# A change to a kernel

A Trainium2 kernel in raw Bass. Each change is traced through the code before it is run; then its result is given, and at the end why.

## The inputs

From the reference program:

~~~python
kernel_name = 'mk_audio_tower_d1_tok_audfeat1024_r4_a0508b'
~~~

The reference program's inputs, by name, type and shape:

~~~text
x: float32 [64, 125, 256]
L0_tok_Wd: float32 [512, 512]
L0_tok_bd: float32 [512]
L0_tok_Wp: float32 [256, 512]
L0_tok_bp: float32 [256]
L0_tok_gamma: float32 [256]
L0_tok_beta: float32 [256]
L0_attn_Wq: float32 [256, 256]
L0_attn_Wk: float32 [256, 256]
L0_attn_Wv: float32 [256, 256]
L0_attn_Wo: float32 [256, 256]
L0_attn_W_down_kv: float32 [256, 64]
L0_attn_W_up_k: float32 [64, 256]
L0_attn_W_up_v: float32 [64, 256]
L0_ffn_W1: float32 [4, 256, 1024]
L0_ffn_b1: float32 [4, 1024]
L0_ffn_W2: float32 [4, 1024, 256]
L0_ffn_b2: float32 [4, 256]
L0_ffn_Wu: float32 [256, 1]
L0_ffn_bu: float32 [1]
~~~

## The kernel

This version passes the check below. Parts that the changes do not touch are left out, as marked.

~~~python
from contextlib import ExitStack
import concourse.bass as bass
from concourse import mybir
F32 = mybir.dt.float32
F32R = mybir.dt.float32r
ALU = mybir.AluOpType
ACT = mybir.ActivationFunctionType
AX = mybir.AxisListType
P = 128
CLIPS, FRAMES, D = 64, 125, 256
S = FRAMES // 2
HALF = 64
TILES = CLIPS // 2
ROWS = 2 * S
F2D = 2 * D
HEADS, DH, LAT = 16, 16, 64
QUADS, HPQ = 4, 4
FF, EXPERTS = 1024, 4
KD, KF, KT = D // P, F2D // P, FF // P
CHUNKS, TPC = 8, TILES // 8
CW = TPC * ROWS
LN_EPS = 1e-5
CLAMP = 10000.0
SCALE_INV = 16.0
LAST_LAG = 4
PEELED = 3
WCOLS = KD * FF
PREP = 2 * WCOLS // CHUNKS
def build(nc, x, Wd, bd, Wp, bp, gamma, beta, Wq, Wk, Wv, Wo, Wdown, Wupk, Wupv,
          W1, b1, W2, b2, Wu, bu, c_ident, c_decay, c_headmask, c_gate, out):
    ctx = ExitStack()
    with ctx:
        def sem(name):
            return ctx.enter_context(nc.semaphore(name))
        def sb(name, shape, dt=F32, stack=None):
            return (stack or ctx).enter_context(nc.sbuf_tensor(name, shape, dt))
# ... lines 37 to 39 left out
        we_hi = [sb("we_hi0", [P, 2 * WCOLS], F32R)]
        we_lo = [sb("we_lo0", [P, 2 * WCOLS], F32R)]
        ident = sb("ident_sb", [P, P])
# ... lines 43 to 50 left out
        neg_bu = sb("neg_bu", [P, 1])
# ... lines 52 to 54 left out
        psum = ctx.enter_context(nc.psum_tensor("psum", [P, 8, 512], F32))
        scratch = resid[:, :, :].rearrange("p t d -> p (t d)")
        used = [0]
        def stage(cols):
            used[0] += cols
            return scratch[:, used[0] - cols:used[0]]
        wd_raw = stage(KF * F2D).rearrange("p (a b) -> p a b", a=KF)
        wp_raw = stage(KD * F2D).rearrange("p (a b) -> p a b", a=KD)
        wk_raw = stage(KD * D)
        wv_raw = stage(KD * D)
        wkv = stage(KD * D).rearrange("p (a b) -> p a b", a=KD)
        wkvT = stage(KD * D).rearrange("p (a b) -> p a b", a=KD)
        wdown = stage(KD * LAT).rearrange("p (a b) -> p a b", a=KD)
        b1_raw = stage(P)
        we_raw0 = stage(WCOLS)
        bias_raw = stage(F2D + D)
# ... lines 71 to 76 left out
        wq = sb("wq", [P, KD, D], stack=pa)
        wo = sb("wo", [P, KD, D], stack=pa)
        wkvd = sb("wkvd", [P, KD, LAT], stack=pa)
        wup = sb("wup", [LAT, 2 * D], stack=pa)
        bias2 = sb("bias2", [P, F2D + D], F32R, pa)
# ... lines 82 to 85 left out
        decay = sb("decay", [P, S], stack=pa)
# ... lines 87 to 91 left out
        ha_hi = sb("ha_hi", [P, 2 * TPC, HALF], F32R, pa)
        ha_lo = sb("ha_lo", [P, 2 * TPC, HALF], F32R, pa)
# ... lines 94 to 98 left out
        h0_stats = sb("h0_stats", [P, 6], stack=pa)
        h0_mv = sb("h0_mv", [P, 2], stack=pa)
# ... lines 101 to 103 left out
        h1_mv = sb("h1_mv", [P, 2], stack=pa)
        h1_ve = sb("h1_ve", [P, 1], stack=pa)
        h1_rstd = sb("h1_rstd", [P, 1], stack=pa)
# ... lines 107 to 111 left out
        k_exp = sb("k_exp", [P, QUADS, HPQ, S], stack=pa)
# ... lines 113 to 120 left out
        xn2 = sb("xn2", [P, D], stack=pa)
# ... lines 122 to 130 left out
        bk_f, bk_y, bk_s, bk_h, bk_x, bk_o = (0, 5, 6), 1, 3, 5, 6, 7
# ... lines 132 to 137 left out
        ps_sc_h = ps_sc.rearrange("p b (h k) -> p b h k", k=S)
# ... lines 139 to 145 left out
        ps_k = psum[:, bk_s + 1, 0:KD * P].rearrange("p (m c) -> p m c", m=KD)
        ps_pv = psum[:, bk_o, :].rearrange("p (h b e d) -> p h b e d", h=HEADS // 2, b=2, e=2)
        ps_e = psum[:, bk_y:bk_y + 2, :].rearrange("p b (j d) -> p (b j) d", j=2)
        ld_tok, ld_att, ld_small, ld_b1, ld_up = (sem(s) for s in ("ld_tok", "ld_att", "ld_small", "ld_b1", "ld_up"))
        ld_bias, ld_we0, ld_we = sem("ld_bias"), sem("ld_we0"), sem("ld_we")
        zeroed, wkv_sum, setup_pe, setup_hi, setup_lo = (sem(s) for s in ("zeroed", "wkv_sum", "setup_pe", "setup_hi", "setup_lo"))
        bias_h, bias_done, we0_hi, we0_lo = sem("bias_h"), sem("bias_done"), sem("we0_hi"), sem("we0_lo")
# ... lines 153 to 156 left out
        y_normed, y_scaled, h0_ok = sem("y_normed"), sem("y_scaled"), sem("h0_ok")
        h0_st_ok, h0_mv_ok, h0_ve_ok, h0_rstd_ok = sem("h0_st_ok"), sem("h0_mv_ok"), sem("h0_ve_ok"), sem("h0_rstd_ok")
# ... lines 159 to 161 left out
        sc_sum, sc_clipped, sc_decayed, max_ok, sc_shifted = (sem(s) for s in ("sc_sum", "sc_clipped", "sc_decayed", "max_ok", "sc_shifted"))
        probs_ok, sum_ok, inv_ok, p_turned, pT_ok = (sem(s) for s in ("probs_ok", "sum_ok", "inv_ok", "p_turned", "pT_ok"))
        pv_sum, o_ok, o_turned, oT_ok, at_sum = (sem(s) for s in ("pv_sum", "o_ok", "o_turned", "oT_ok", "at_sum"))
        h1_ok, h1_st_ok, h1_mv_ok, h1_ve_ok, h1_rstd_ok = (sem(s) for s in ("h1_ok", "h1_st_ok", "h1_mv_ok", "h1_ve_ok", "h1_rstd_ok"))
        xn2_ok, xn2_turned, x2_hi_ok, x2_lo_ok, logit_ok = (sem(s) for s in ("xn2_ok", "xn2_turned", "x2_hi_ok", "x2_lo_ok", "logit_ok"))
        g_exp, g_step, w_ok = sem("g_exp"), sem("g_step"), sem("w_ok")
        f1_sum, h_ok, h_hi_ok, h_lo_ok, f2_sum = (sem(s) for s in ("f1_sum", "h_ok", "h_hi_ok", "h_lo_ok", "f2_sum"))
        h_pad, y_added, b2_added = sem("h_pad"), sem("y_added"), sem("b2_added")
        we_hi_ok, we_lo_ok, stored = sem("we_hi_ok"), sem("we_lo_ok"), sem("stored")
        N_SPLIT = KF + KF // 2
        N_SMALL = 9
        def runs(n, lag):
            return not isinstance(n, int) or 0 <= n - lag < TILES
        def wait(eng, s, n, more=0, each=1):
            if isinstance(n, int):
                count = min(n + more, TILES) * each
                if count > 0:
                    eng.wait_ge(s, count)
            else:
                eng.wait_ge(s, (n + more) * each)
        def tile_rows(t):
            return resid[:, bass.ds(t, 1), :].rearrange("p t d -> p (t d)")
        def clips_of(bank):
            return psum[:, bank, 0:CW].rearrange("p (b t) -> p b t", t=S)
        def steps(eng, step):
            for m in range(PEELED):
                for j in range(TPC):
                    step(m, j, TPC * m + j)
            with eng.Fori(PEELED, CHUNKS) as m:
                for j in range(TPC):
                    step(m, j, m * TPC + j)
            for j in range(LAST_LAG):
                step(CHUNKS, j, TILES + j)
        def ffn_in_window(m):
            return not isinstance(m, int) or m >= 2
        def older(m, age):
            return not isinstance(m, int) or m >= age
        def chunks(eng, chunk):
            chunk(0, CHUNKS - 1)
            for e in range(1, EXPERTS):
                chunk(e, 0)
                with eng.Fori(1, CHUNKS) as c:
                    chunk(e, c)
        block = ctx.enter_context(nc.Block())
        @block.sync
        def _(sp):
            for t in range(2):
                sp.dma_start(wd_raw[:, 2 * t:2 * t + 2, :], Wd.rearrange("(a p) f -> p a f", p=P)[:, 2 * t:2 * t + 2, :]).then_inc(ld_tok, 16)
            sp.dma_start(ident[:, :], c_ident).then_inc(ld_small, 16)
            sp.dma_start(wp_raw, Wp.rearrange("(a p) f -> p a f", p=P)).then_inc(ld_tok, 16)
            sp.wait_ge(zeroed, 1)
            def load_x(n):
                if not runs(n, 0):
                    return
                wait(sp, x_turned, n)
                for half in range(2):
                    rows = x[bass.ds(2 * n + half, 1), 0:2 * S, :].rearrange("a (t j) d -> (a t) (j d)", j=2)
                    for a, b in ((0, 48), (48, S)):
                        sp.dma_start(x_sb[HALF * half + a:HALF * half + b, :], rows[a:b, :]).then_inc(x_loaded, 16)
            load_x(0)
            for row in (0, 32):
                sp.dma_start(bias_raw[row:row + 1, 0:F2D], bd.rearrange("(a d) -> a d", a=1)).then_inc(ld_bias, 16)
                sp.dma_start(bias_raw[row:row + 1, F2D:], bp.rearrange("(a d) -> a d", a=1)).then_inc(ld_bias, 16)
            for src, dst in ((Wk, wk_raw), (Wv, wv_raw), (Wdown, wdown), (Wq, wq), (Wo, wo)):
                d = dst if len(dst.shape) == 3 else dst.rearrange("p (a b) -> p a b", a=KD)
                sp.dma_start(d[:, :, :], src.rearrange("(a p) f -> p a f", p=P)).then_inc(ld_att, 16)
            sp.dma_start(wup[:, 0:D], Wupk).then_inc(ld_up, 16)
            sp.dma_start(wup[:, D:], Wupv).then_inc(ld_up, 16)
            sp.dma_start(b1_raw[0:EXPERTS * KT, :], b1.rearrange("e (f p) -> (e f) p", p=P)).then_inc(ld_b1, 16)
            sp.dma_start(gamma_b[:, :], gamma.partition_broadcast(P)).then_inc(ld_small, 16)
            sp.dma_start(beta_b[:, :], beta.partition_broadcast(P)).then_inc(ld_small, 16)
            sp.dma_start(wu_b[:, :], Wu.rearrange("d o -> (d o)").partition_broadcast(P)).then_inc(ld_small, 16)
            sp.dma_start(neg_bu[:, :], bu.partition_broadcast(P)).then_inc(ld_small, 16)
            sp.dma_start(decay[:, :], c_decay).then_inc(ld_small, 16)
            sp.dma_start(headmask[:, :], c_headmask).then_inc(ld_small, 16)
            sp.dma_start(gate[:, :], c_gate).then_inc(ld_small, 16)
            sp.dma_start(b2_b[:, :, :].rearrange("p e d -> p (e d)"), b2.rearrange("e d -> (e d)").partition_broadcast(P)).then_inc(ld_small, 16)
            sp.dma_start(we_raw0.rearrange("p (k f) -> p k f", k=KD), W1[0].rearrange("(k p) f -> p k f", p=P)).then_inc(ld_we0, 16)
            def step(m, j, n):
                if isinstance(n, int) and n == 0:
                    return
                load_x(n)
                if isinstance(n, int) and n == 1:
                    sp.wait_ge(we0_lo, 1)
                    sp.dma_start(we_raw0.rearrange("p (k f) -> p k f", k=KT), W2[0].rearrange("(k p) f -> p k f", p=P)).then_inc(ld_we0, 16)
            steps(sp, step)
            sp.wait_ge(y_sum, TILES)
            for e in range(1, EXPERTS):
                if e > 1:
                    sp.wait_ge(we_lo_ok, CHUNKS * (e - 1))
                sp.dma_start(we_raw[:, 0:WCOLS].rearrange("p (k f) -> p k f", k=KD), W1[e].rearrange("(k p) f -> p k f", p=P)).then_inc(ld_we, 16)
                sp.dma_start(we_raw[:, WCOLS:].rearrange("p (k f) -> p k f", k=KT), W2[e].rearrange("(k p) f -> p k f", p=P)).then_inc(ld_we, 16)
            with sp.Fori(0, CHUNKS) as c:
                sp.wait_ge(y_added, c * TPC + TPC * ((EXPERTS - 1) * CHUNKS + 1))
                sp.wait_ge(b2_added, c * TPC + TPC * ((EXPERTS - 1) * CHUNKS + 1))
                for half in range(2):
                    for j in range(TPC):
                        o = out[bass.ds(2 * TPC * c + (2 * j + half), 1), :, :].rearrange("a t d -> (a t) d")
                        r = resid[:, bass.ds(TPC * c + j, 1), :].rearrange("p t d -> p (t d)")
                        for a, b in ((0, 48), (48, S)):
                            sp.dma_start(o[a:b, :], r[HALF * half + a:HALF * half + b, :]).then_inc(stored, 16)
            sp.wait_ge(stored, 16 * 4 * TILES)
        @block.gpsimd
        def _(pool):
            nc.gpsimd.memset(x_sb[:, :], 0.0).then_inc(zeroed, 1)
            nc.gpsimd.memset(bias2[:, :].bitcast(F32), 0.0).then_inc(zeroed, 1)
            nc.gpsimd.memset(ones[:, :].bitcast(F32), 1.0).then_inc(zeroed, 1)
            nc.gpsimd.memset(neg_half[:, :], -0.5).then_inc(zeroed, 1)
            nc.gpsimd.memset(eps[:, :], LN_EPS).then_inc(zeroed, 1)
            nc.gpsimd.memset(probs[:, :, :], 0.0).then_inc(zeroed, 1)
            nc.gpsimd.memset(q_bd[:, :, :], 0.0).then_inc(zeroed, 1)
            nc.gpsimd.memset(v_bd[:, :, :, :, :], 0.0).then_inc(zeroed, 1)
            for ha in (ha_hi, ha_lo):
                nc.gpsimd.memset(ha[:, :, S:].bitcast(F32), 0.0).then_inc(h_pad, 1)
            pool.wait_ge(ld_small, N_SMALL * 16)
            def rstd(n, mv, mv_ok, ve, ve_ok, r, r_ok):
                wait(pool, mv_ok, n, 1)
                nc.gpsimd.tensor_tensor(ve[:, :], mv[:, 1:2], eps[:, :], ALU.add).then_inc(ve_ok, 1)
                wait(pool, ve_ok, n, 1)
                nc.gpsimd.tensor_tensor(r[:, :], ve[:, :], neg_half[:, :], ALU.pow).then_inc(r_ok, 1)
            def pause():
                nc.gpsimd.tensor_tensor(tick[:, :], eps[:, :], eps[:, :], ALU.add)
            def step(m, j, n):
                if runs(n, 1):
                    h = tile_rows(n - 1)
                    wait(pool, y_normed, n - 1, 1)
                    pause()
                    nc.gpsimd.tensor_tensor(h, h, gamma_b[:, :], ALU.mult).then_inc(y_scaled, 1)
                    wait(pool, y_scaled, n - 1, 1)
                    pause()
                    nc.gpsimd.tensor_tensor(h, h, beta_b[:, :], ALU.add).then_inc(h0_ok, 1)
                if runs(n, 4):
                    rstd(n - 4, h1_mv, h1_mv_ok, h1_ve, h1_ve_ok, h1_rstd, h1_rstd_ok)
                if runs(n, 1):
                    rstd(n - 1, h0_mv, h0_mv_ok, h0_ve, h0_ve_ok, h0_rstd, h0_rstd_ok)
                if runs(n, 0):
                    rstd(n, y_mv, y_mv_ok, y_ve, y_ve_ok, y_rstd, y_rstd_ok)
                if runs(n, 1):
                    wait(pool, k_cp_ok, n - 1, 1)
                    wait(pool, sc_sum, n - 1)
                    nc.gpsimd.tensor_tensor(
                        k_exp[:, :, :, :],
                        k_cp[:, :, :].unsqueeze(2).broadcast_to([P, QUADS, HPQ, S]),
                        headmask[:, :].unsqueeze(1).unsqueeze(3).broadcast_to([P, QUADS, HPQ, S]),
                        ALU.mult).then_inc(k_exp_ok, 1)
                if isinstance(n, int) and n < 2:
                    part = slice(n * WCOLS, (n + 1) * WCOLS)
                    pool.wait_ge(we0_hi, n + 1)
                    nc.gpsimd.tensor_tensor(we_lo[0][:, part], we_raw0, we_hi[0][:, part].bitcast(F32),
                                            ALU.subtract).then_inc(we0_lo, 1)
            steps(pool, step)
            pool.wait_ge(at_sum, TILES)
            for h in (h_hi, h_lo):
                nc.gpsimd.memset(h[:, :, :, S:].bitcast(F32), 0.0).then_inc(h_pad, 1)
            for e in range(1, EXPERTS):
                with pool.Fori(0, CHUNKS) as c:
                    part = bass.ds(PREP * c, PREP)
                    pool.wait_ge(we_hi_ok, c + (CHUNKS * (e - 1) + 1))
                    nc.gpsimd.tensor_tensor(we_lo[e % 2][:, part], we_raw[:, part],
                                            we_hi[e % 2][:, part].bitcast(F32), ALU.subtract).then_inc(we_lo_ok, 1)
        @block.scalar
        def _(act):
# ... lines 324 to 338 left out
            def hidden_relu(e, g, f, bank):
                act.wait_ge(f1_sum, g * KT + (f + 1))
                nc.scalar.activation(psum[:, bank, 0:CW], psum[:, bank, 0:CW], ACT.Relu,
                                     bias=b1T[:, e * KT + f:e * KT + f + 1]).then_inc(h_ok, 1)
            def hidden_hi(g, f, bank, hi, used):
                act.wait_ge(h_ok, g * KT + (f + 1))
                if not isinstance(used, int) or used > 0:
                    act.wait_ge(f2_sum, used)
                nc.scalar.activation(hi[:, :, 0:S], clips_of(bank), ACT.Copy).then_inc(h_hi_ok, 1)
            def gate_exp(c):
                act.wait_ge(logit_ok, c * TPC + TPC)
                nc.scalar.activation(u_exp[:, :], logit[:, :], ACT.Exp, bias=neg_bu[:, 0:1], scale=-1.0).then_inc(g_exp, 1)
            def step(m, j, n):
# ... lines 352 to 369 left out
                    wait(act, hid_turned, n)
                    nc.scalar.activation(hid[:, :], ps_h, ACT.Tanh).then_inc(hid_ok, 1)
                if ffn_in_window(m):
                    hidden_relu(0, m - 2, 2 * j + 1, bk_f[0])
                if runs(n, 4):
                    wait(act, xn2_turned, n - 4, 1)
                    nc.scalar.activation(
                        x2_hi[:, :, bass.ds(ROWS * (n - 4), ROWS)].rearrange("p k (b t) -> p k b t", b=2),
                        ps_x2T.rearrange("p (k b t) -> p k b t", k=KD, b=2)[:, :, :, 0:S], ACT.Copy).then_inc(x2_hi_ok, 1)
                if ffn_in_window(m):
                    hidden_hi(m - 2, 2 * j + 1, bk_f[0], ha_hi, (m - 2) * KT + (2 * j + 1))
                if runs(n, 2):
                    wait(act, sc_shifted, n - 2, 1)
                    nc.scalar.activation(probs[:, :, 0:S], probs[:, :, 0:S], ACT.Exp).then_inc(probs_ok, 1)
                if runs(n, 0):
                    wait(act, hid_turned, n, 1)
                    nc.scalar.activation(xT_hi[:, :, :], ps_hT, ACT.Copy).then_inc(hidT_hi_ok, 1)
                if runs(n, 2):
                    wait(act, v_sum, n - 2, 1)
# ... lines 389 to 422 left out
                                q_bd[HALF * clip:HALF * (clip + 1), odd::2, HALF * clip:HALF * (clip + 1)],
                                ps_q[HALF * odd:HALF * (odd + 1), :, HALF * clip:HALF * (clip + 1)], ACT.Copy)
                    last.then_inc(q_ok, 1)
                if isinstance(n, int) and n < 2:
                    act.wait_ge(ld_we0, 16 * (n + 1))
                    nc.scalar.activation(we_hi[0][:, n * WCOLS:(n + 1) * WCOLS], we_raw0, ACT.Copy).then_inc(we0_hi, 1)
            steps(act, step)
            gate_exp(CHUNKS - 1)
            act.wait_ge(at_sum, TILES)
            act.wait_ge(xn2_turned, TILES)
            act.wait_ge(g_exp, CHUNKS)
            act.wait_ge(w_ok, CHUNKS)
            def split_next(e, c):
                part = bass.ds(PREP * c, PREP)
                act.wait_ge(ld_we, 32 * (e + 1))
                if e:
                    act.wait_ge(f2_sum, KT * CHUNKS * e)
                nc.scalar.activation(we_hi[(e + 1) % 2][:, part], we_raw[:, part], ACT.Copy).then_inc(we_hi_ok, 1)
            def chunk(e, c):
                g = c + CHUNKS * e
                for f in range(KT):
                    bank = bk_f[f % 3]
                    hidden_relu(e, g, f, bank)
                    hidden_hi(g, f, bank, h_hi[:, f % 4, :, :], g * KT + (f - 3) if f >= 4 or e else 0)
                    if e == 0:
                        split_next(0, f)
                    if f == KT - 3 and 0 < e < EXPERTS - 1:
                        split_next(e, c)
            chunks(act, chunk)
        @block.vector
        def _(dve):
            for k in range(N_SPLIT):
# ... lines 455 to 457 left out
                else:
                    two = slice(2 * (k - KF), 2 * (k - KF) + 2)
                    dst = wpT_lo[:, two, :].rearrange("p a d -> p (a d)")
                    hi = wpT_hi[:, two, :].rearrange("p a d -> p (a d)")
                nc.vector.tensor_tensor(dst, psum[:, k, :], hi.bitcast(F32), ALU.subtract).then_inc(setup_lo, 1)
            dve.wait_ge(ld_att, 5 * 16)
            nc.vector.tensor_tensor(wkv[:, :, :].rearrange("p a b -> p (a b)"), wk_raw, wv_raw, ALU.add).then_inc(wkv_sum, 1)
            dve.wait_ge(zeroed, 8)
            dve.wait_ge(ld_bias, 64)
            hi32 = bias2[32:33, :]
            bias_lo = k_exp[:, :, :, :].rearrange("p c h k -> p (c h k)")[32:33, 0:F2D + D]
            nc.vector.tensor_copy(hi32, bias_raw[32:33, :]).then_inc(bias_done, 1)
            dve.wait_ge(bias_done, 1)
            nc.vector.tensor_tensor(bias_lo, bias_raw[32:33, :], hi32.bitcast(F32), ALU.subtract).then_inc(bias_done, 1)
            dve.wait_ge(bias_done, 2)
            nc.vector.tensor_copy(hi32, bias_lo).then_inc(bias_done, 1)
            dve.wait_ge(ld_small, N_SMALL * 16)
            nc.vector.tensor_scalar(neg_bu[:, :], neg_bu[:, :], -1.0, None, ALU.mult).then_inc(g_step, 1)
            def hidden_lo(g, f, bank, hi, lo):
                dve.wait_ge(h_hi_ok, g * KT + (f + 1))
                nc.vector.tensor_tensor(lo[:, :, 0:S], clips_of(bank), hi[:, :, 0:S].bitcast(F32), ALU.subtract).then_inc(h_lo_ok, 1)
            def weight(e, t):
                return w_gate[:, e, :][:, bass.ds(t, 1)]
            def add_output(e, c, g):
                dve.wait_ge(b2_added, g * TPC + TPC)
                dve.wait_ge(f2_sum, g * KT + KT)
                for j in range(TPC):
                    t = tile_rows(c * TPC + j)
                    nc.vector.scalar_tensor_tensor(out=t, in0=ps_e[:, j, :], scalar=weight(e, c * TPC + j), in1=t,
                                                   op0=ALU.mult, op1=ALU.add).then_inc(y_added, 1)
            def add_bias(e, t, g):
                if not isinstance(g, int) or g > 0:
                    dve.wait_ge(y_added, g * TPC)
                nc.vector.scalar_tensor_tensor(out=tile_rows(t), in0=b2_b[:, e, :], scalar=weight(e, t), in1=tile_rows(t),
                                               op0=ALU.mult, op1=ALU.add).then_inc(b2_added, 1)
            def gate_weights(c):
# ... lines 494 to 498 left out
                for e in range(EXPERTS):
                    last = nc.vector.tensor_scalar(w_step[:, e, :], u[:, :], gate[:, e:e + 1],
                                                   gate[:, EXPERTS + e:EXPERTS + e + 1], ALU.is_gt, ALU.mult)
                last.then_inc(g_step, 1)
                dve.wait_ge(g_step, c * 3 + 4)
                nc.vector.tensor_tensor(w_gate[:, :, bass.ds(c * TPC, TPC)], w_step[:, :, :],
                                        u[:, :].unsqueeze(1).broadcast_to([P, EXPERTS, TPC]), ALU.mult).then_inc(w_ok, 1)
            def step(m, j, n):
                if runs(n, 1):
                    wait(dve, y_rstd_ok, n - 1, 1)
                    if isinstance(n, int) and n == 1:
                        dve.wait_ge(setup_hi, N_SPLIT + 3)
                        dve.wait_ge(setup_pe, N_SPLIT + 2)
                    nc.vector.tensor_scalar(tile_rows(n - 1), ps_y, y_mv[:, 0:1], y_rstd[:, 0:1],
                                            ALU.subtract, ALU.mult).then_inc(y_normed, 1)
                if j == 0 and older(m, 3):
                    add_output(0, m - 3, m - 3)
# ... lines 516 to 525 left out
                if runs(n, 4):
                    nc.vector.bn_aggr(h1_mv[:, :], h1_stats[:, :]).then_inc(h1_mv_ok, 1)
                if runs(n, 2):
                    wait(dve, sc_sum, n - 2, 1)
                    nc.vector.tensor_scalar(ps_sc, ps_sc, -CLAMP * SCALE_INV, CLAMP * SCALE_INV,
                                            ALU.max, ALU.min).then_inc(sc_clipped, 1)
                if runs(n, 1):
                    wait(dve, h0_ok, n - 1, 1)
                if runs(n, 2):
                    wait(dve, sc_clipped, n - 2, 1)
                    nc.vector.tensor_tensor(ps_sc_h, ps_sc_h,
                                            decay[:, :].unsqueeze(1).unsqueeze(1).broadcast_to([P, 2, 2 * HPQ, S]),
                                            ALU.mult).then_inc(sc_decayed, 1)
                if runs(n, 1):
                    nc.vector.bn_stats(h0_stats[:, :], tile_rows(n - 1)).then_inc(h0_st_ok, 1)
                    wait(dve, h0_st_ok, n - 1, 1)
                if runs(n, 4):
                    wait(dve, h1_rstd_ok, n - 4, 1)
                    wait(dve, xn2_turned, n - 4)
                    nc.vector.tensor_scalar(xn2[:, :], tile_rows(n - 4), h1_mv[:, 0:1], h1_rstd[:, 0:1],
                                            ALU.subtract, ALU.mult).then_inc(xn2_ok, 1)
                if runs(n, 1):
                    nc.vector.bn_aggr(h0_mv[:, :], h0_stats[:, :]).then_inc(h0_mv_ok, 1)
                if runs(n, 2):
                    wait(dve, sc_decayed, n - 2, 1)
                    nc.vector.tensor_reduce(row_max[:, :].rearrange("p (b h) -> p b h", b=2), ps_sc_h, AX.X, ALU.max).then_inc(max_ok, 1)
                    wait(dve, max_ok, n - 2, 1)
                    wait(dve, p_turned, n - 2)
                    nc.vector.tensor_tensor(
                        probs[:, :, 0:S].rearrange("p (b h) k -> p b h k", b=2), ps_sc_h,
                        row_max[:, :].rearrange("p (b h) -> p b h", b=2).unsqueeze(3).broadcast_to([P, 2, 2 * HPQ, S]),
                        ALU.subtract).then_inc(sc_shifted, 1)
                if ffn_in_window(m):
                    hidden_lo(m - 2, 2 * j + 1, bk_f[0], ha_hi, ha_lo)
                if runs(n, 4):
                    wait(dve, x2_hi_ok, n - 4, 1)
                    cols = bass.ds(ROWS * (n - 4), ROWS)
                    nc.vector.tensor_tensor(
                        x2_lo[:, :, cols].rearrange("p k (b t) -> p k b t", b=2),
                        ps_x2T.rearrange("p (k b t) -> p k b t", k=KD, b=2)[:, :, :, 0:S],
                        x2_hi[:, :, cols].rearrange("p k (b t) -> p k b t", b=2).bitcast(F32),
                        ALU.subtract).then_inc(x2_lo_ok, 1)
                if runs(n, 3):
                    wait(dve, pv_sum, n - 3, 1)
# ... lines 570 to 617 left out
            def chunk(e, c):
                g = c + CHUNKS * e
                if e and isinstance(c, int):
                    add_output(e - 1, CHUNKS - 1, g - 1)
                else:
                    add_output(e, c - 1, g - 1)
                for f in range(KT):
                    hidden_lo(g, f, bk_f[f % 3], h_hi[:, f % 4, :, :], h_lo[:, f % 4, :, :])
                    if f >= TPC:
                        add_bias(e, c * TPC + (f - TPC), g)
            chunks(dve, chunk)
            add_output(EXPERTS - 1, CHUNKS - 1, CHUNKS * EXPERTS - 1)
        @block.tensor
        def _(pe):
            pe.wait_ge(ld_tok, 3 * 16)
            pe.wait_ge(ld_small, N_SMALL * 16)
            for k in range(KF):
                for g in range(KF):
                    last = nc.tensor.transpose(psum[:, k, g * P:(g + 1) * P], wd_raw[:, g, k * P:(k + 1) * P], ident[:, :])
                last.then_inc(setup_pe, 1)
            for k2 in range(KF // 2):
                for i in range(2):
                    for d in range(KD):
                        k = 2 * k2 + i
# ... lines 642 to 644 left out
            pe.wait_ge(wkv_sum, 1)
            pe.wait_ge(ld_b1, 16)
            for j in range(KD):
                for i in range(KD):
                    nc.tensor.transpose(psum[:, 6, (KD * j + i) * P:(KD * j + i + 1) * P], wkv[:, i, j * P:(j + 1) * P], ident[:, :])
            nb = EXPERTS * KT
            nc.tensor.transpose(psum[:, 7, 0:nb], b1_raw[0:nb, :], ident[0:nb, 0:nb]).then_inc(setup_pe, 1)
            pe.wait_ge(setup_hi, N_SPLIT + 2)
            for i in range(KD):
                for j in range(KD):
                    last = nc.tensor.matmul(psum[:, 7, 128 + i * LAT:128 + (i + 1) * LAT], wkvT[:, j, i * P:(i + 1) * P],
                                            wdown[:, j, :], start=(j == 0), stop=(j == KD - 1))
            last.then_inc(setup_pe, 1)
            pe.wait_ge(setup_lo, N_SPLIT)
            pe.wait_ge(setup_hi, N_SPLIT + 3)
            pe.wait_ge(bias_h, 1)
            pe.wait_ge(bias_done, 3)
            pe.wait_ge(ld_up, 32)
            def split_product(dst, lhs_hi, lhs_lo, rhs_hi, rhs_lo, first, last):
                nc.tensor.matmul(dst, lhs_hi, rhs_hi, start=first, stop=False)
                nc.tensor.matmul(dst, lhs_hi, rhs_lo, start=False, stop=False)
                return nc.tensor.matmul(dst, lhs_lo, rhs_hi, start=False, stop=last)
            def first_layer(e, g, c, f, bank, free):
                if not isinstance(free, int) or free > 0:
                    pe.wait_ge(h_lo_ok, free)
                w_hi = we_hi[e % 2][:, 0:WCOLS].rearrange("p (k f) -> p k f", k=KD)
                w_lo = we_lo[e % 2][:, 0:WCOLS].rearrange("p (k f) -> p k f", k=KD)
                cols, feats = bass.ds(c * CW, CW), slice(f * P, (f + 1) * P)
                for k in range(KD):
                    last = split_product(psum[:, bank, 0:CW], w_hi[:, k, feats], w_lo[:, k, feats],
                                         x2_hi[:, k, cols], x2_lo[:, k, cols], k == 0, k == KD - 1)
                last.then_inc(f1_sum, 1)
            def rows_of(h, j):
                return h[:, 2 * j:2 * j + 2, :].rearrange("p b t -> p (b t)")
            def second_layer(e, g, f, hi, lo):
                pe.wait_ge(h_lo_ok, g * KT + (f + 1))
                if f == 0 and (not isinstance(g, int) or g > 0):
                    pe.wait_ge(y_added, g * TPC)
                w_hi = we_hi[e % 2][:, WCOLS:].rearrange("p (k d) -> p k d", k=KT)
                w_lo = we_lo[e % 2][:, WCOLS:].rearrange("p (k d) -> p k d", k=KT)
                for j in range(TPC):
                    last = split_product(ps_e[:, j, :], rows_of(hi, j), rows_of(lo, j), w_hi[:, f, :], w_lo[:, f, :],
                                         f == 0 and j % 2 == 0, f == KT - 1 and j % 2 == 1)
                last.then_inc(f2_sum, 1)
            def step(m, j, n):
                ffn, g = ffn_in_window(m), m - 2
                if runs(n, 3):
                    wait(pe, probs_ok, n - 3, 1)
                    wait(pe, lat_ok, n - 2, 1)
                    wait(pe, v_ok, n - 3, 1)
# ... lines 695 to 717 left out
                if runs(n, 0):
                    wait(pe, xT_lo_ok, n, 1)
                    wait(pe, y_normed, n)
                    nc.tensor.matmul(ps_h, ones[:, :], bias2[:, 0:F2D], start=True, stop=False)
                    for k in range(KF):
                        last = split_product(ps_h, xT_hi[:, k, :], xT_lo[:, k, :], wdT_hi[:, k, :], wdT_lo[:, k, :],
                                             False, k == KF - 1)
                    last.then_inc(hid_sum, 1)
                if ffn:
                    first_layer(0, g, g, 2 * j + 1, bk_f[0], g * KT + (2 * j + 1))
                if runs(n, 4):
                    wait(pe, xn2_ok, n - 4, 1)
                    if runs(n, 0):
                        wait(pe, xT_lo_ok, n, 1)
                    for k in range(KD):
                        last = nc.tensor.transpose(ps_x2T[:, k * P:(k + 1) * P], xn2[:, k * P:(k + 1) * P], ident[:, :])
                    last.then_inc(xn2_turned, 1)
                if ffn:
                    second_layer(0, g, 2 * j, ha_hi, ha_lo)
                if runs(n, 3):
                    wait(pe, pT_ok, n - 3, 1)
# ... lines 739 to 796 left out
                                                    start=(k == 0), stop=(k == KD - 1))
                    last.then_inc(q_sum, 1)
                if isinstance(m, int) and m == 1 and j == TPC - 1:
                    pe.wait_ge(we0_lo, 2)
                    pe.wait_ge(h_pad, 2)
            steps(pe, step)
            pe.wait_ge(h1_ok, TILES)
            pe.wait_ge(x2_lo_ok, TILES)
            pe.wait_ge(y_normed, TILES)
            pe.wait_ge(h_pad, 4)
            def chunk(e, c):
                g = c + CHUNKS * e
                if e:
                    pe.wait_ge(we_lo_ok, CHUNKS * e)
                for f in range(3):
                    first_layer(e, g, c, f, bk_f[f], g * KT)
                for f in range(KT):
                    second_layer(e, g, f, h_hi[:, f % 4, :, :], h_lo[:, f % 4, :, :])
                    if f + 3 < KT:
                        first_layer(e, g, c, f + 3, bk_f[f % 3], g * KT + (f + 1))
            chunks(pe, chunk)
_INS = ['x', 'L0_tok_Wd', 'L0_tok_bd', 'L0_tok_Wp', 'L0_tok_bp', 'L0_tok_gamma', 'L0_tok_beta', 'L0_attn_Wq',
        'L0_attn_Wk', 'L0_attn_Wv', 'L0_attn_Wo', 'L0_attn_W_down_kv', 'L0_attn_W_up_k', 'L0_attn_W_up_v',
        'L0_ffn_W1', 'L0_ffn_b1', 'L0_ffn_W2', 'L0_ffn_b2', 'L0_ffn_Wu', 'L0_ffn_bu']
_OUT = (CLIPS, S, D)
def constants():
    import numpy as np
    row = np.arange(P) % HALF
    decay = np.exp(np.float32(-0.01 * 0.01) * np.abs(row[:, None] - np.arange(S)[None, :]).astype(np.float32))
    headmask = (row[:, None] // DH == np.arange(HPQ)[None, :]).astype(np.float32)
    step = (np.arange(EXPERTS)[None, :] - row[:, None]) % EXPERTS + 1
    gate = np.concatenate([np.where(step == 1, -1.0, (step - 1) / EXPERTS), 1.0 / step], axis=1)
    return {"c_ident": np.eye(P, dtype=np.float32), "c_decay": (decay / np.float32(SCALE_INV)).astype(np.float32),
            "c_headmask": headmask, "c_gate": gate.astype(np.float32)}
def kernel(**inputs):
# ... lines 832 to 838 left out
    for name in _INS + list(tables):
        a = _np.ascontiguousarray(tables[name] if name in tables else inputs[name])
        arrays[f"in_{name}_dram"] = a
        args.append(nc.dram_tensor(f"in_{name}_dram", a.shape, _mybir.dt.from_np(a.dtype), kind="ExternalInput").ap())
    args.append(nc.dram_tensor("out_0_dram", _OUT, F32, kind="ExternalOutput").ap())
# ... lines 844 to 847 left out
~~~

## The check

Each version is built for the chip and then run in the instruction-level simulator with its race detector on. The run must end, and the outputs must be finite and agree with the reference within bounds. A version can fail by a data race, a semaphore race, a deadlock, NaN or inf, wrong values, a read of memory that it has not written, or a refusal by the build. The simulator fills memory that was never written with NaN and refuses most reads of bytes that still belong to an earlier tile.

## Change 1, to the kernel above

~~~diff
--- before.py
+++ after.py
@@ -146,7 +146,8 @@
         ps_k = psum[:, bk_s + 1, 0:KD * P].rearrange("p (m c) -> p m c", m=KD)
         ps_pv = psum[:, bk_o, :].rearrange("p (h b e d) -> p h b e d", h=HEADS // 2, b=2, e=2)
         ps_e = psum[:, bk_y:bk_y + 2, :].rearrange("p b (j d) -> p (b j) d", j=2)
-        ld_tok, ld_att, ld_small, ld_b1, ld_up = (sem(s) for s in ("ld_tok", "ld_att", "ld_small", "ld_b1", "ld_up"))
+        ld_ident, ld_wd, ld_wp, ld_kv, ld_down = (sem(s) for s in ("ld_ident", "ld_wd", "ld_wp", "ld_kv", "ld_down"))
+        ld_att, ld_small, ld_b1, ld_up = (sem(s) for s in ("ld_att", "ld_small", "ld_b1", "ld_up"))
         ld_bias, ld_we0, ld_we = sem("ld_bias"), sem("ld_we0"), sem("ld_we")
         zeroed, wkv_sum, setup_pe, setup_hi, setup_lo = (sem(s) for s in ("zeroed", "wkv_sum", "setup_pe", "setup_hi", "setup_lo"))
         bias_h, bias_done, we0_hi, we0_lo = sem("bias_h"), sem("bias_done"), sem("we0_hi"), sem("we0_lo")
@@ -169,7 +170,7 @@
         h_pad, y_added, b2_added = sem("h_pad"), sem("y_added"), sem("b2_added")
         we_hi_ok, we_lo_ok, stored = sem("we_hi_ok"), sem("we_lo_ok"), sem("stored")
         N_SPLIT = KF + KF // 2
-        N_SMALL = 9
+        N_SMALL = 8
         def runs(n, lag):
             return not isinstance(n, int) or 0 <= n - lag < TILES
         def wait(eng, s, n, more=0, each=1):
@@ -194,6 +195,16 @@
                 step(CHUNKS, j, TILES + j)
         def ffn_in_window(m):
             return not isinstance(m, int) or m >= 2
+        PARTS = 2 * TPC
+        def part0(n):
+            return slice(n * 2 * WCOLS // PARTS, (n + 1) * 2 * WCOLS // PARTS)
+        def raw_part(n):
+            a = n % (PARTS // 2) * 2 * WCOLS // PARTS
+            return we_raw0[:, a:a + 2 * WCOLS // PARTS]
+        def drains(m):
+            return isinstance(m, int) and m == CHUNKS
+        def bank_of(m, f):
+            return bk_h if drains(m) and f % 2 else bk_f[0]
         def older(m, age):
             return not isinstance(m, int) or m >= age
         def chunks(eng, chunk):
@@ -205,10 +216,10 @@
         block = ctx.enter_context(nc.Block())
         @block.sync
         def _(sp):
+            sp.dma_start(ident[:, :], c_ident).then_inc(ld_ident, 16)
             for t in range(2):
-                sp.dma_start(wd_raw[:, 2 * t:2 * t + 2, :], Wd.rearrange("(a p) f -> p a f", p=P)[:, 2 * t:2 * t + 2, :]).then_inc(ld_tok, 16)
-            sp.dma_start(ident[:, :], c_ident).then_inc(ld_small, 16)
-            sp.dma_start(wp_raw, Wp.rearrange("(a p) f -> p a f", p=P)).then_inc(ld_tok, 16)
+                sp.dma_start(wd_raw[:, 2 * t:2 * t + 2, :], Wd.rearrange("(a p) f -> p a f", p=P)[:, 2 * t:2 * t + 2, :]).then_inc(ld_wd, 16)
+            sp.dma_start(wp_raw, Wp.rearrange("(a p) f -> p a f", p=P)).then_inc(ld_wp, 16)
             sp.wait_ge(zeroed, 1)
             def load_x(n):
                 if not runs(n, 0):
@@ -222,12 +233,12 @@
             for row in (0, 32):
                 sp.dma_start(bias_raw[row:row + 1, 0:F2D], bd.rearrange("(a d) -> a d", a=1)).then_inc(ld_bias, 16)
                 sp.dma_start(bias_raw[row:row + 1, F2D:], bp.rearrange("(a d) -> a d", a=1)).then_inc(ld_bias, 16)
-            for src, dst in ((Wk, wk_raw), (Wv, wv_raw), (Wdown, wdown), (Wq, wq), (Wo, wo)):
+            sp.dma_start(b1_raw[0:EXPERTS * KT, :], b1.rearrange("e (f p) -> (e f) p", p=P)).then_inc(ld_b1, 16)
+            for src, dst, done in ((Wk, wk_raw, ld_kv), (Wv, wv_raw, ld_kv), (Wdown, wdown, ld_down), (Wq, wq, ld_att), (Wo, wo, ld_att)):
                 d = dst if len(dst.shape) == 3 else dst.rearrange("p (a b) -> p a b", a=KD)
-                sp.dma_start(d[:, :, :], src.rearrange("(a p) f -> p a f", p=P)).then_inc(ld_att, 16)
+                sp.dma_start(d[:, :, :], src.rearrange("(a p) f -> p a f", p=P)).then_inc(done, 16)
             sp.dma_start(wup[:, 0:D], Wupk).then_inc(ld_up, 16)
             sp.dma_start(wup[:, D:], Wupv).then_inc(ld_up, 16)
-            sp.dma_start(b1_raw[0:EXPERTS * KT, :], b1.rearrange("e (f p) -> (e f) p", p=P)).then_inc(ld_b1, 16)
             sp.dma_start(gamma_b[:, :], gamma.partition_broadcast(P)).then_inc(ld_small, 16)
             sp.dma_start(beta_b[:, :], beta.partition_broadcast(P)).then_inc(ld_small, 16)
             sp.dma_start(wu_b[:, :], Wu.rearrange("d o -> (d o)").partition_broadcast(P)).then_inc(ld_small, 16)
@@ -241,8 +252,8 @@
                 if isinstance(n, int) and n == 0:
                     return
                 load_x(n)
-                if isinstance(n, int) and n == 1:
-                    sp.wait_ge(we0_lo, 1)
+                if isinstance(n, int) and n == PARTS // 2:
+                    sp.wait_ge(we0_lo, PARTS // 2)
                     sp.dma_start(we_raw0.rearrange("p (k f) -> p k f", k=KT), W2[0].rearrange("(k p) f -> p k f", p=P)).then_inc(ld_we0, 16)
             steps(sp, step)
             sp.wait_ge(y_sum, TILES)
@@ -273,6 +284,12 @@
             nc.gpsimd.memset(v_bd[:, :, :, :, :], 0.0).then_inc(zeroed, 1)
             for ha in (ha_hi, ha_lo):
                 nc.gpsimd.memset(ha[:, :, S:].bitcast(F32), 0.0).then_inc(h_pad, 1)
+            pool.wait_ge(ld_bias, 64)
+            hi32 = bias2[32:33, :]
+            pool.wait_ge(zeroed, 8)
+            nc.gpsimd.tensor_copy(hi32, bias_raw[32:33, :]).then_inc(bias_done, 1)
+            pool.wait_ge(bias_done, 1)
+            nc.gpsimd.tensor_tensor(hi32, bias_raw[32:33, :], hi32.bitcast(F32), ALU.subtract).then_inc(bias_done, 1)
             pool.wait_ge(ld_small, N_SMALL * 16)
             def rstd(n, mv, mv_ok, ve, ve_ok, r, r_ok):
                 wait(pool, mv_ok, n, 1)
@@ -304,10 +321,9 @@
                         k_cp[:, :, :].unsqueeze(2).broadcast_to([P, QUADS, HPQ, S]),
                         headmask[:, :].unsqueeze(1).unsqueeze(3).broadcast_to([P, QUADS, HPQ, S]),
                         ALU.mult).then_inc(k_exp_ok, 1)
-                if isinstance(n, int) and n < 2:
-                    part = slice(n * WCOLS, (n + 1) * WCOLS)
+                if isinstance(n, int) and n < PARTS:
                     pool.wait_ge(we0_hi, n + 1)
-                    nc.gpsimd.tensor_tensor(we_lo[0][:, part], we_raw0, we_hi[0][:, part].bitcast(F32),
+                    nc.gpsimd.tensor_tensor(we_lo[0][:, part0(n)], raw_part(n), we_hi[0][:, part0(n)].bitcast(F32),
                                             ALU.subtract).then_inc(we0_lo, 1)
             steps(pool, step)
             pool.wait_ge(at_sum, TILES)
@@ -370,14 +386,14 @@
                     wait(act, hid_turned, n)
                     nc.scalar.activation(hid[:, :], ps_h, ACT.Tanh).then_inc(hid_ok, 1)
                 if ffn_in_window(m):
-                    hidden_relu(0, m - 2, 2 * j + 1, bk_f[0])
+                    hidden_relu(0, m - 2, 2 * j + 1, bank_of(m, 2 * j + 1))
                 if runs(n, 4):
                     wait(act, xn2_turned, n - 4, 1)
                     nc.scalar.activation(
                         x2_hi[:, :, bass.ds(ROWS * (n - 4), ROWS)].rearrange("p k (b t) -> p k b t", b=2),
                         ps_x2T.rearrange("p (k b t) -> p k b t", k=KD, b=2)[:, :, :, 0:S], ACT.Copy).then_inc(x2_hi_ok, 1)
                 if ffn_in_window(m):
-                    hidden_hi(m - 2, 2 * j + 1, bk_f[0], ha_hi, (m - 2) * KT + (2 * j + 1))
+                    hidden_hi(m - 2, 2 * j + 1, bank_of(m, 2 * j + 1), ha_hi, (m - 2) * KT + (2 * j + 1))
                 if runs(n, 2):
                     wait(act, sc_shifted, n - 2, 1)
                     nc.scalar.activation(probs[:, :, 0:S], probs[:, :, 0:S], ACT.Exp).then_inc(probs_ok, 1)
@@ -423,9 +439,9 @@
                                 q_bd[HALF * clip:HALF * (clip + 1), odd::2, HALF * clip:HALF * (clip + 1)],
                                 ps_q[HALF * odd:HALF * (odd + 1), :, HALF * clip:HALF * (clip + 1)], ACT.Copy)
                     last.then_inc(q_ok, 1)
-                if isinstance(n, int) and n < 2:
-                    act.wait_ge(ld_we0, 16 * (n + 1))
-                    nc.scalar.activation(we_hi[0][:, n * WCOLS:(n + 1) * WCOLS], we_raw0, ACT.Copy).then_inc(we0_hi, 1)
+                if isinstance(n, int) and n < PARTS:
+                    act.wait_ge(ld_we0, 16 if n < PARTS // 2 else 32)
+                    nc.scalar.activation(we_hi[0][:, part0(n)], raw_part(n), ACT.Copy).then_inc(we0_hi, 1)
             steps(act, step)
             gate_exp(CHUNKS - 1)
             act.wait_ge(at_sum, TILES)
@@ -460,19 +476,8 @@
                     dst = wpT_lo[:, two, :].rearrange("p a d -> p (a d)")
                     hi = wpT_hi[:, two, :].rearrange("p a d -> p (a d)")
                 nc.vector.tensor_tensor(dst, psum[:, k, :], hi.bitcast(F32), ALU.subtract).then_inc(setup_lo, 1)
-            dve.wait_ge(ld_att, 5 * 16)
+            dve.wait_ge(ld_kv, 32)
             nc.vector.tensor_tensor(wkv[:, :, :].rearrange("p a b -> p (a b)"), wk_raw, wv_raw, ALU.add).then_inc(wkv_sum, 1)
-            dve.wait_ge(zeroed, 8)
-            dve.wait_ge(ld_bias, 64)
-            hi32 = bias2[32:33, :]
-            bias_lo = k_exp[:, :, :, :].rearrange("p c h k -> p (c h k)")[32:33, 0:F2D + D]
-            nc.vector.tensor_copy(hi32, bias_raw[32:33, :]).then_inc(bias_done, 1)
-            dve.wait_ge(bias_done, 1)
-            nc.vector.tensor_tensor(bias_lo, bias_raw[32:33, :], hi32.bitcast(F32), ALU.subtract).then_inc(bias_done, 1)
-            dve.wait_ge(bias_done, 2)
-            nc.vector.tensor_copy(hi32, bias_lo).then_inc(bias_done, 1)
-            dve.wait_ge(ld_small, N_SMALL * 16)
-            nc.vector.tensor_scalar(neg_bu[:, :], neg_bu[:, :], -1.0, None, ALU.mult).then_inc(g_step, 1)
             def hidden_lo(g, f, bank, hi, lo):
                 dve.wait_ge(h_hi_ok, g * KT + (f + 1))
                 nc.vector.tensor_tensor(lo[:, :, 0:S], clips_of(bank), hi[:, :, 0:S].bitcast(F32), ALU.subtract).then_inc(h_lo_ok, 1)
@@ -504,6 +509,9 @@
                 nc.vector.tensor_tensor(w_gate[:, :, bass.ds(c * TPC, TPC)], w_step[:, :, :],
                                         u[:, :].unsqueeze(1).broadcast_to([P, EXPERTS, TPC]), ALU.mult).then_inc(w_ok, 1)
             def step(m, j, n):
+                if isinstance(n, int) and n == 1:
+                    dve.wait_ge(ld_small, N_SMALL * 16)
+                    nc.vector.tensor_scalar(neg_bu[:, :], neg_bu[:, :], -1.0, None, ALU.mult).then_inc(g_step, 1)
                 if runs(n, 1):
                     wait(dve, y_rstd_ok, n - 1, 1)
                     if isinstance(n, int) and n == 1:
@@ -529,6 +537,11 @@
                     wait(dve, sc_sum, n - 2, 1)
                     nc.vector.tensor_scalar(ps_sc, ps_sc, -CLAMP * SCALE_INV, CLAMP * SCALE_INV,
                                             ALU.max, ALU.min).then_inc(sc_clipped, 1)
+                if runs(n, 4):
+                    wait(dve, h1_rstd_ok, n - 4, 1)
+                    wait(dve, xn2_turned, n - 4)
+                    nc.vector.tensor_scalar(xn2[:, :], tile_rows(n - 4), h1_mv[:, 0:1], h1_rstd[:, 0:1],
+                                            ALU.subtract, ALU.mult).then_inc(xn2_ok, 1)
                 if runs(n, 1):
                     wait(dve, h0_ok, n - 1, 1)
                 if runs(n, 2):
@@ -539,11 +552,6 @@
                 if runs(n, 1):
                     nc.vector.bn_stats(h0_stats[:, :], tile_rows(n - 1)).then_inc(h0_st_ok, 1)
                     wait(dve, h0_st_ok, n - 1, 1)
-                if runs(n, 4):
-                    wait(dve, h1_rstd_ok, n - 4, 1)
-                    wait(dve, xn2_turned, n - 4)
-                    nc.vector.tensor_scalar(xn2[:, :], tile_rows(n - 4), h1_mv[:, 0:1], h1_rstd[:, 0:1],
-                                            ALU.subtract, ALU.mult).then_inc(xn2_ok, 1)
                 if runs(n, 1):
                     nc.vector.bn_aggr(h0_mv[:, :], h0_stats[:, :]).then_inc(h0_mv_ok, 1)
                 if runs(n, 2):
@@ -556,7 +564,7 @@
                         row_max[:, :].rearrange("p (b h) -> p b h", b=2).unsqueeze(3).broadcast_to([P, 2, 2 * HPQ, S]),
                         ALU.subtract).then_inc(sc_shifted, 1)
                 if ffn_in_window(m):
-                    hidden_lo(m - 2, 2 * j + 1, bk_f[0], ha_hi, ha_lo)
+                    hidden_lo(m - 2, 2 * j + 1, bank_of(m, 2 * j + 1), ha_hi, ha_lo)
                 if runs(n, 4):
                     wait(dve, x2_hi_ok, n - 4, 1)
                     cols = bass.ds(ROWS * (n - 4), ROWS)
@@ -629,12 +637,13 @@
             add_output(EXPERTS - 1, CHUNKS - 1, CHUNKS * EXPERTS - 1)
         @block.tensor
         def _(pe):
-            pe.wait_ge(ld_tok, 3 * 16)
-            pe.wait_ge(ld_small, N_SMALL * 16)
+            pe.wait_ge(ld_ident, 16)
+            pe.wait_ge(ld_wd, 32)
             for k in range(KF):
                 for g in range(KF):
                     last = nc.tensor.transpose(psum[:, k, g * P:(g + 1) * P], wd_raw[:, g, k * P:(k + 1) * P], ident[:, :])
                 last.then_inc(setup_pe, 1)
+            pe.wait_ge(ld_wp, 16)
             for k2 in range(KF // 2):
                 for i in range(2):
                     for d in range(KD):
@@ -650,6 +659,7 @@
             nb = EXPERTS * KT
             nc.tensor.transpose(psum[:, 7, 0:nb], b1_raw[0:nb, :], ident[0:nb, 0:nb]).then_inc(setup_pe, 1)
             pe.wait_ge(setup_hi, N_SPLIT + 2)
+            pe.wait_ge(ld_down, 16)
             for i in range(KD):
                 for j in range(KD):
                     last = nc.tensor.matmul(psum[:, 7, 128 + i * LAT:128 + (i + 1) * LAT], wkvT[:, j, i * P:(i + 1) * P],
@@ -658,8 +668,7 @@
             pe.wait_ge(setup_lo, N_SPLIT)
             pe.wait_ge(setup_hi, N_SPLIT + 3)
             pe.wait_ge(bias_h, 1)
-            pe.wait_ge(bias_done, 3)
-            pe.wait_ge(ld_up, 32)
+            pe.wait_ge(bias_done, 2)
             def split_product(dst, lhs_hi, lhs_lo, rhs_hi, rhs_lo, first, last):
                 nc.tensor.matmul(dst, lhs_hi, rhs_hi, start=first, stop=False)
                 nc.tensor.matmul(dst, lhs_hi, rhs_lo, start=False, stop=False)
@@ -688,6 +697,9 @@
                 last.then_inc(f2_sum, 1)
             def step(m, j, n):
                 ffn, g = ffn_in_window(m), m - 2
+                if isinstance(n, int) and n == 1:
+                    pe.wait_ge(ld_att, 32)
+                    pe.wait_ge(ld_up, 32)
                 if runs(n, 3):
                     wait(pe, probs_ok, n - 3, 1)
                     wait(pe, lat_ok, n - 2, 1)
@@ -724,7 +736,11 @@
                                              False, k == KF - 1)
                     last.then_inc(hid_sum, 1)
                 if ffn:
-                    first_layer(0, g, g, 2 * j + 1, bk_f[0], g * KT + (2 * j + 1))
+                    if drains(m) and j == 0:
+                        pe.wait_ge(y_normed, TILES)
+                    first_layer(0, g, g, 2 * j + 1, bank_of(m, 2 * j + 1), g * KT + (2 * j + (0 if drains(m) else 1)))
+                    if drains(m):
+                        second_layer(0, g, 2 * j, ha_hi, ha_lo)
                 if runs(n, 4):
                     wait(pe, xn2_ok, n - 4, 1)
                     if runs(n, 0):
@@ -732,7 +748,7 @@
                     for k in range(KD):
                         last = nc.tensor.transpose(ps_x2T[:, k * P:(k + 1) * P], xn2[:, k * P:(k + 1) * P], ident[:, :])
                     last.then_inc(xn2_turned, 1)
-                if ffn:
+                if ffn and not drains(m):
                     second_layer(0, g, 2 * j, ha_hi, ha_lo)
                 if runs(n, 3):
                     wait(pe, pT_ok, n - 3, 1)
@@ -797,7 +813,7 @@
                                                     start=(k == 0), stop=(k == KD - 1))
                     last.then_inc(q_sum, 1)
                 if isinstance(m, int) and m == 1 and j == TPC - 1:
-                    pe.wait_ge(we0_lo, 2)
+                    pe.wait_ge(we0_lo, PARTS)
                     pe.wait_ge(h_pad, 2)
             steps(pe, step)
             pe.wait_ge(h1_ok, TILES)
~~~

### Trace

1. Hunks in order.
- Semaphores: `ld_tok` goes; `ld_ident`, `ld_wd`, `ld_wp`, `ld_kv`, `ld_down` are added.
- `N_SMALL` 9 to 8.
- Helpers: `PARTS` = 16 / 2 = 8 (`2 * TPC`, TPC = 4), `part0`, `raw_part`, `drains`, `bank_of`.
- Sync: loads re-keyed; `b1_raw` load earlier; the `W2[0]` load into `we_raw0` moves to n = 4 behind `we0_lo >= 4`.
- GpSimd: the bias hi/lo split moves here, in place on `bias2[32:33, :]` (F32R); `we_lo[0]` is written in 8 parts.
- Scalar: odd-f bank through `bank_of`; `we_hi[0]` in 8 parts.
- Vector: `ld_kv` wait; bias block removed; `neg_bu` negation moves to n = 1; `xn2` moves earlier; `hidden_lo` bank.
- Tensor: new load waits; `bias_done` 3 to 2; `ld_att`, `ld_up` at n = 1; drain window uses bank `bk_h` = 5 and reorders; `we0_lo` to 8.

2. Load counts. The expression "16 / 2" in step 1 is wrong; `PARTS` is simply 2 × 4 = 8. `ld_small` now has gamma, beta, wu, neg_bu, decay, headmask, gate, b2: 8 DMAs, 128 = `N_SMALL * 16`. `ld_ident` 16, `ld_wd` 32, `ld_wp` 16, `ld_kv` 32, `ld_down` 16, `ld_att` 32 (Wq, Wo). Every wait names the full total, so no partial count can meet it. `ld_we0` is waited at 16 and 32; the second DMA is issued only after `we0_lo >= 4`, which follows Scalar's wait at 16 through `we0_hi`.

3. Lost transitive waits. Vector dropped `zeroed >= 8`, `ld_bias` and an early `ld_small`. GpSimd waits `zeroed >= 8` and `ld_small` before any step, and Vector's step 1 waits `ld_small` and `y_rstd_ok`, which GpSimd raises after those. `decay` is first read at n = 2. Tensor waits `bias_done >= 2`, raised after `zeroed >= 8`, covering `ones` and `bias2`. `wdown` is read after `pe.wait_ge(ld_down, 16)`. Tensor's first reads of `wq`, `wo`, `wup`, and Scalar's setup waits for `bias_raw` (`bias_h`), are in left-out lines.

4. Weight parts. 2·WCOLS/PARTS = 4096/8 = 512. n = 0: `part0` 0:512, raw 0:512. n = 3: 1536:2048, raw 1536:2048. n = 4: 2048:2560, `a` = 0. n = 7: 3584:4096, raw 1536:2048. All n < 8 lie in the peeled ints (n < 12). Does the W2 DMA overwrite `we_raw0` under a reader? `we0_lo >= 4` follows GpSimd's four reads, each behind `we0_hi >= n + 1`, so Scalar's four reads are complete too. A cycle? Sync issues `load_x(4)` before the wait; `we0_lo` 4 comes at the end of GpSimd step 3, which needs nothing from the W2 load. Scalar blocks at the end of step 4 on `ld_we0 >= 32`, which Sync issues without Scalar's step 5. Tensor waits `we0_lo >= 8` at n = 7, before m = 2 reads.

5. Bias split on GpSimd. `bias_done` reaches 1 after the copy, 2 after the subtract; Tensor waits 2. The copy follows the `bias2` memset through `zeroed >= 8`; the subtract follows the copy through `bias_done >= 1`; the Trainium skill ("GPSIMD Engine Reference") requires such a wait between Pool instructions reading another core's writes, while these two both use only row 32. All operands are SBUF at partition 32, a quadrant start. Output and second input are the same bytes exactly, elementwise: row 32 becomes raw − hi, rounded to F32R, the value the old three steps produced. A GpSimd F32R output already exists in `we_lo[0]`. On a GpSimd copy that casts to F32R, the Trainium skill does not say.

6. `neg_bu` and `g_step`. The negation gives `g_step` = 1 at n = 1, keeping `c * 3 + 4` valid provided `gate_weights` is first called after it; those call sites are left out. `gate_exp(0)` waits `logit_ok >= 4`, a count that belongs to tiles lagged by 4 steps, far behind n = 1. The producer of `logit_ok` is not printed.

7. `xn2` moved. It now follows `bn_aggr(h1_mv)` closely. Is `h1_mv` read stale? `h1_rstd_ok` comes from GpSimd after `h1_mv_ok`. Deadlock? GpSimd's step n reaches `rstd(n - 4)` after `y_normed` for n − 1, raised at the start of Vector's step n, and then needs `h1_mv_ok`, raised just before. Vector's wait can be met. `xn2_turned` wait moved with it.

8. Drain window, m = 8, g = 6, n = 32..35. Odd f use bank 5, even f (left out) stay on bank 0. Tensor: `first_layer(f = 2j+1)` waits `h_lo_ok >= 48 + 2j`. j = 0: 48, all of g = 5. j = 1: 50, so f = 0, 1 are consumed and bank 5 from f = 1 is free. j = 3: 54 covers f = 5. Scalar relu on bank 5 waits `f1_sum >= 48 + 2j + 2`; Vector reads after `h_hi_ok`. Tensor writing bank 5 now overlaps Scalar and Vector on bank 0: different banks. Does even f + 1 on bank 0 stay safe? Its wait is left out; `second_layer(2j)` waited `h_lo_ok >= 49 + 2j` earlier on Tensor, which frees bank 0.

9. Other users of bank 5. `ps_h` is by name `bk_h`; its users run under `runs(n, 0)`, false from n = 32. Tile 31's last use precedes `y_normed >= 32` if `ps_y` descends from `hid`; Vector raises it first thing in step 32, so the wait is satisfiable. Whether `ps_y`, `ps_hT`, `ps_q` or another lagged tensor lives in bank 5 is set in left-out lines 132 to 145, so a conflict at n = 32..35 is neither shown nor excluded. After the steps, `chunk(0, 7)` writes bank 5 behind `h_lo_ok >= 56`.

10. Moved `second_layer` in the drain. It now precedes the `xn2` transpose. At j = 0 it waits `y_added >= 24`, from `add_output(0, 5, 5)` early in Vector's step 32, and `h_lo_ok >= 49`, from Vector's even `hidden_lo`. Could that depend on `xn2_turned` for n − 4? Scalar's printed wait on it stands after the odd relu; the even `hidden_hi` is not in the printed stretch after that wait up to line 388, and the odd `hidden_hi` waits `f2_sum >= 49 + 2j`, so the even one must come before. Vector's `xn2` waits only the previous tile's `xn2_turned`. The even `hidden_lo` position is unprinted; no cycle appears in the printed lines.

11. Weighing. Counts, part slices and the `we_raw0` reuse close on printed waits. Open points are unprinted aliases of bank 5 in the drain (possible race), and the GpSimd F32R copy (possible refusal). The riskiest new access is Tensor's write to bank 5 at n = 32, closed by `pe.wait_ge(y_normed, TILES)` and `h_lo_ok >= g * KT + 2 * j`. The forecast is a pass.

Verdict before the run: it passes the check (chance of passing: 66 in 100).

### Result

The version failed with a data race.

~~~text
RaceCondition: Serialization hazard (Pool instruction with Q7 core 2 writing SBUF partitions 32-47 then Pool instruction with Q7 core 0 writing SBUF partitions 32-47): the earlier instruction is Pool instruction #14 and engine Pool is only synchronized with Pool instructions through #12 when the current instruction issues; two Q7 cores both reading, or both writing, the same 16 SBUF partitions at the same time can corrupt data and hang the Pool engine (seen on trn2 hardware). Make the Pool engine wait for the earlier instruction's completion before it issues the current one.
Earlier instruction:
I-486 :  PL Memset out=[dt.float32@ha_lo_set+62:[[512, 128], [64, 8], [1, 2]]] mode=Const constant=0  update:S[h_pad]++1
Current instruction:
I-489 :  PL TensorCopy wait:S[zeroed]>=8 out=[dt.float32r@bias2_set+24576:[[768, 1], [1, 768]]] in=[dt.float32@resid_set+269568:[[8192, 1], [1, 768]]]  update:S[bias_done]++1
~~~

## Trying a fix

Pool #14 is the memset of `ha_lo[:, :, S:]`, which increments `h_pad`; its core 2 writes partitions 32-47. The current instruction is the `tensor_copy` that change 1 put on GpSimd. Its operands start at partition 32, and cores are counted from that start, so core 0 writes there. `pool.wait_ge(zeroed, 8)` counts only the eight memsets through #12; the two pad memsets behind them report to `h_pad`, on which nothing waits here. Core 0 can therefore start the copy while core 2 still writes the padding, although the tensors differ. A repair has to order both pad memsets before the copy: `h_pad >= 2`. The opposite switch, from the subtract on core 0 back to full-height instructions, has no direct wait either, only a longer chain through Tensor and Vector; `bias_done >= 2` states it there.

~~~diff
--- before.py
+++ after.py
@@ -288,7 +288,9 @@
             hi32 = bias2[32:33, :]
             pool.wait_ge(zeroed, 8)
+            pool.wait_ge(h_pad, 2)
             nc.gpsimd.tensor_copy(hi32, bias_raw[32:33, :]).then_inc(bias_done, 1)
             pool.wait_ge(bias_done, 1)
             nc.gpsimd.tensor_tensor(hi32, bias_raw[32:33, :], hi32.bitcast(F32), ALU.subtract).then_inc(bias_done, 1)
+            pool.wait_ge(bias_done, 2)
             pool.wait_ge(ld_small, N_SMALL * 16)
             def rstd(n, mv, mv_ok, ve, ve_ok, r, r_ok):
~~~

Both pad memsets precede the new `h_pad` wait and depend on nothing later, so it can be met; increments 3 and 4 come after it on Pool. The subtract supplies `bias_done` 2 itself. No increment or byte is added. Both changes of core numbering are then ordered. What remains is a fault hidden by this early stop: the drain's use of bank 5, unprinted setup waits, or the F32R bias result. Those hold on the printed lines, so a pass is likelier. Chance of passing: 77 in 100.

The patched version passed the check.

The pass confirms that `pool.wait_ge(h_pad, 2)` cures the reported fault; the patched version was not run on a chip. `pool.wait_ge(bias_done, 2)` was not tested alone, so its need is unproven. The "longer chain through Tensor and Vector" said to cover that place already is partly a guess: the lines that raise `y_mv_ok` are left out.

## Why change 1 failed

Two Q7 cores must not both write, or both read, the same 16 partitions at once, whatever the tensors; the message states the rule and reports corruption and hangs on trn2. The Trainium skill ("GPSIMD Engine Reference") agrees that consecutive Pool instructions are no barrier between cores. Before the change the copy ran on Vector and every GpSimd operand began at partition 0, so each core kept to its own partitions.

The trace in hindsight. Step 5 went wrong. It states "The copy follows the `bias2` memset through `zeroed >= 8`" and "All operands are SBUF at partition 32, a quadrant start." Both hold, but the step checked only writers of the same bytes and treated the start partition as a question of legality. It cited the warning about unordered cores and considered it only for the subtract, never for the copy's neighbours on GpSimd, two memsets ending in `.then_inc(h_pad, 1)`.

Step 11 then ranked Tensor's write to bank 5 as the riskiest access. The patched version leaves both of its open points, the bank 5 drain and the F32R copy, as they were, and it passed in the simulator.

To carry over. Q7 cores are counted from an operand's start partition, so GpSimd instructions that start at different partitions can reach the same 16 partitions through different cores. When such an instruction is added to GpSimd, list every earlier GpSimd instruction in which another core reads the 16 partitions that this one reads, or writes those that it writes, whatever the tensor, and check that a wait, direct or through a chain, covers its completion. Then do the same for the GpSimd instructions that follow it.
